# A change to a kernel

A Trainium2 kernel in raw Bass. Each change is traced through the code before it is run; then its result is given, and at the end why.

## The inputs

From the reference program:

~~~python
kernel_name = 'mk_adj_resnorm_d2_adj_r2_21b5a4'
_drawn_inputs = setup_inputs
def setup_inputs(seed: int=0):
    np.random.seed(seed)
    _w = jnp.asarray
    def _rec_inputs():
        import jax
        import jax.numpy as jnp
        _gk = jax.random.key(seed)
        x = -0.0005207 + 1.001 * jax.random.normal(jax.random.fold_in(_gk, 1), (4096, 128), jnp.float32)
        _a = jax.random.bernoulli(jax.random.fold_in(_gk, 2), 0.00390625, (4096, 4096))
        _a = jnp.logical_or(_a, jnp.swapaxes(_a, -1, -2))
        _a = jnp.logical_or(_a, jnp.eye(4096, dtype=bool))
        adj = _a.astype(jnp.int32)
        return (x, adj)
    x, adj = _rec_inputs()
    def _L0_gnn_setup():
        import jax, jax.numpy as jnp
        import numpy as np
        N, IN_DIM, OUT_DIM = (4096, 128, 128)
        NEG_INF = -1000000000.0
        key = jax.random.key(seed)
        k1, k2, k3, k4 = jax.random.split(key, 4)
        X = jax.random.normal(k1, (N, IN_DIM), dtype=jnp.float32)
        A = jax.random.randint(k2, (N, N), 0, 2).astype(jnp.int32)
        W_fc = jax.random.normal(k3, (IN_DIM, OUT_DIM), dtype=jnp.float32) * (1.0 / np.sqrt(IN_DIM))
        b_fc = jnp.zeros((OUT_DIM,), dtype=jnp.float32)
        w_att = jax.random.normal(k4, (2 * OUT_DIM,), dtype=jnp.float32) * (1.0 / np.sqrt(2 * OUT_DIM))
        b_att = jnp.zeros((), dtype=jnp.float32)
        return {'X': X, 'A': A, 'W_fc': W_fc, 'b_fc': b_fc, 'w_att': w_att, 'b_att': b_att}
    _L0_gnn_all = _L0_gnn_setup()
    _L0_gnn_in = {k: v for k, v in _L0_gnn_all.items() if k in ('W_fc', 'b_fc', 'w_att', 'b_att')}
    del _L0_gnn_all
    def _L1_gnn_setup():
        import jax, jax.numpy as jnp
        import numpy as np
        N = 4096
        D = 128
        NEG_SLOPE = 0.01
        MASK_VAL = -1000000000000.0
        key = jax.random.key(seed)
        k1, k2, k3, k4 = jax.random.split(key, 4)
        x = jax.random.normal(k1, (N, D), dtype=jnp.float32)
        adj = jax.random.randint(k2, (N, N), 0, 2, dtype=jnp.int32)
        W = jax.random.normal(k3, (D, D), dtype=jnp.float32) * (1.0 / np.sqrt(D))
        a = jax.random.normal(k4, (2 * D, 1), dtype=jnp.float32) * (1.0 / np.sqrt(2 * D))
        return {'x': x, 'adj': adj, 'W': W, 'a': a}
    _L1_gnn_all = _L1_gnn_setup()
    _L1_gnn_in = {k: v for k, v in _L1_gnn_all.items() if k in ('W', 'a')}
    del _L1_gnn_all
    return {'x': x, 'adj': adj, 'L0_gnn_W_fc': _L0_gnn_in['W_fc'], 'L0_gnn_b_fc': _L0_gnn_in['b_fc'], 'L0_gnn_w_att': _L0_gnn_in['w_att'], 'L0_gnn_b_att': _L0_gnn_in['b_att'], 'L1_gnn_W': _L1_gnn_in['W'], 'L1_gnn_a': _L1_gnn_in['a']}
def setup_inputs(seed=0):
    import zlib
    import numpy as np
    out = dict(_drawn_inputs(seed))
    spreads = {'L0_gnn_b_fc': (0.0, 0.1)}
    factors = {}
    for name, (base, spread) in spreads.items():
        noise = np.random.default_rng([zlib.crc32(name.encode()), seed]).standard_normal(out[name].shape)
        drawn = base * np.exp(spread * noise) if base else spread * noise
        out[name] = jnp.asarray(drawn.astype(out[name].dtype))
    for name, factor in factors.items():
        out[name] = (out[name] * factor).astype(out[name].dtype)
    return out
~~~

## The kernel

This version passes the check below. Parts that the changes do not touch are left out, as marked.

~~~python
from contextlib import ExitStack
import concourse.bass as bass
from concourse import mybir
F32 = mybir.dt.float32
BF16 = mybir.dt.bfloat16
FP8 = mybir.dt.float8e4
U8 = mybir.dt.uint8
U16 = mybir.dt.uint16
I32 = mybir.dt.int32
ALU = mybir.AluOpType
ACT = mybir.ActivationFunctionType
AX = mybir.AxisListType
P = 128
N = 4096
D = 128
TILES = N // P
PAIRS = TILES // 2
CHUNKS = 4
CW = N // CHUNKS
PARTS = 3
GROUP = 4
GROUPS = TILES // GROUP
BANK = 512
# ... lines 24 to 32 left out
def layer_one(nc, keep, x_rows, adj_rows, w_fc, b_fc, w_att, b_att, w_gat, a_gat):
    store, x_sb, sd1, lsum, sd0, w_out, ident = (keep[n] for n in (
        "store", "x_sb", "sd1", "lsum", "sd0", "w_out", "ident"))
    with ExitStack() as ctx:
        sb = lambda name, shape, dt: ctx.enter_context(nc.sbuf_tensor(name, shape, dt))
        sem = lambda name: ctx.enter_context(nc.semaphore(name))
        parts = sb("parts", [P, TILES, PARTS, D + 1], BF16)
        adj_sb = sb("adj_sb", [P, CHUNKS, CW], I32)
        mask8 = sb("mask8", [P, 2, N], U8)
        stage = sb("stage", [P, 2, N], U8)
        ident16 = sb("ident16", [P, P], BF16)
        att_col = sb("att_col", [P, 2], F32)
        gat_col = sb("gat_col", [P, 2], F32)
        w0sd = sb("w0sd", [P, 2], F32)
        bias_row = sb("bias_row", [P, D], F32)
        avec = sb("avec", [P, 3, D], F32)
        dconst = sb("dconst", [P, 2], F32)
# ... lines 50 to 87 stand in the diff
        ident_ready, ident16_ready, consts_ready = sem("ident_ready"), sem("ident16_ready"), sem("consts_ready")
        pool_step = sem("pool_step")
        bias_added = sem("bias_added")
        w_turned, w_copied, reps_ready, w_made = sem("w_turned"), sem("w_copied"), sem("reps_ready"), sem("w_made")
        w0sd_ready = sem("w0sd_ready")
        dconst_ready, prep_step = sem("dconst_ready"), sem("prep_step")
        x_turned, xT_ready, h_ready, e_in_ready, e_ready = (sem(n) for n in (
            "x_turned", "xT_ready", "h_ready", "e_in_ready", "e_ready"))
        g_ready, hi_ready, rest_ready, mid_ready, parts_ready = (sem(n) for n in (
# ... lines 97 to 105 stand in the diff
            for g in range(4):
                sp.dma_start(x_sb[:, 8 * g:8 * g + 8, :].rearrange("p (q b) f -> p q (b f)", b=2),
                             x_rows[:, 4 * g:4 * g + 4, :]).then_inc(x_landed[g], 16)
            def load(q, first=False):
                for b in range(2):
                    for c in range(CHUNKS):
                        if not (first and b == 0):
                            sp.wait_ge(chunk_done, q * 2 * CHUNKS + (b - 1) * CHUNKS + c + 1)
                        sp.dma_start(adj_sb[:, c, :],
                                     adj_rows[q, b, :, c * CW:(c + 1) * CW]).then_inc(adj_landed[c], 16)
            load(0, first=True)
            with sp.Fori(1, PAIRS) as q:
                load(q)
        @block.gpsimd
        def _(pool):
            nc.gpsimd.memset(ident[:, :], 0.0).then_inc(pool_step, 1)
            pool.wait_ge(pool_step, 1)
            nc.gpsimd.affine_select(out=ident[:, :], in_=ident[:, :], compare_op=ALU.not_equal, fill=1.0,
                                    base=0, pattern=[[-1, P]], channel_multiplier=1).then_inc(ident_ready, 1)
            pool.wait_ge(ident_ready, 1)
# ... lines 126 to 137 stand in the diff
            act.dma_start(w1, w_gat).then_inc(w_landed, 16)
            with nc.allow_non_contiguous_dma(reason="256 single values"):
                act.dma_start(att_col[:, :], w_att.rearrange("(s d) -> d s", s=2)).then_inc(w_small_landed, 16)
                act.dma_start(gat_col[:, :], a_gat.rearrange("(s d) o -> d (s o)", s=2)).then_inc(w_small_landed, 16)
            act.dma_start(bias_row[:, :], b_fc.rearrange("(o d) -> o d", o=1).to_broadcast([P, D])
                          ).then_inc(w_small_landed, 16)
# ... lines 144 to 170 stand in the diff
                    act.wait_ge(sums_ready, t - 1)
                nc.scalar.copy(stage[:, s, :].bitcast(U16),
                               turned[:, s].rearrange("p q l -> p (q l)").bitcast(U16)).then_inc(staged, 1)
# ... lines 174 to 199 stand in the diff
            def link(ins):
                steps[0] += 1
                ins.then_inc(prep_step, 1)
                dve.wait_ge(prep_step, steps[0])
            dve.wait_ge(w_small_landed, 16 * 5)
            nc.vector.tensor_copy(gat_rep, gat_col[:, :].rearrange("p (s o) -> p s o", o=1).to_broadcast([P, 2, P]))
            dve.wait_ge(ident_ready, 1)
            nc.vector.tensor_copy(last_rep, ident[:, P - 1:P].to_broadcast([P, P])).then_inc(reps_ready, 1)
            link(nc.vector.tensor_tensor(att_row, att_row, bias_row[:, :].rearrange("p (o d) -> p o d", o=1)
                                         .to_broadcast([P, 2, D]), ALU.mult))
            link(nc.vector.tensor_reduce(dconst[:, :], att_row, AX.X, ALU.add))
# ... lines 211 to 217 stand in the diff
                if free and c == 0:
# ... lines 219 to 244 stand in the diff
                def step(ins):
                    n[0] += 1
                    ins.then_inc(tile_step, 1)
                def stepped():
                    dve.wait_ge(tile_step, STEPS * t + n[0])
                n = [0]
                dve.wait_ge(sums_ready, t + 1)
                nc.vector.tensor_reduce(sums[:, :], acc[:, s, 0:PARTS * (D + 1)].rearrange(
                    "p (c f) -> p f c", c=PARTS), AX.X, ALU.add).then_inc(acc_drained, 1)
                cvt(0)
                dve.wait_ge(acc_drained, t + 1)
                step(nc.vector.tensor_scalar(held_l[:, :], sums[:, D:D + 1], TINY, None, ALU.max))
                cvt(1)
                stepped()
                step(nc.vector.reciprocal(linv[:, :], held_l[:, :]))
                nc.vector.tensor_copy(lsum[:, bass.ds(t, 1)], held_l[:, :])
                cvt(2)
                stepped()
                xt = x_sb[:, bass.ds(t, 1), :].rearrange("p o f -> p (o f)")
                step(nc.vector.scalar_tensor_tensor(out=y[:, :], in0=sums[:, 0:D], scalar=linv[:, :], in1=xt,
                                                    op0=ALU.mult, op1=ALU.add))
                stepped()
                step(nc.vector.bn_stats(stats[:, :], y[:, :]))
# ... lines 268 to 276 stand in the diff
                                             avec[:, :, :], ALU.mult))
                stepped()
                nc.vector.tensor_reduce(sd1[:, bass.ds(t, 1), :].rearrange("p o c -> p (o c)"), prod[:, :, :],
                                        AX.X, ALU.add)
            def pair(q, first=False, last=False):
                if first:
                    for c in range(CHUNKS):
                        convert(2, 0, c, True)
                else:
                    finish(2 * q - 1, 1, (lambda c: None) if last else (lambda c: convert(2 * q + 2, 0, c, True)))
                finish(2 * q, 0, (lambda c: None) if last else (lambda c: convert(2 * q + 3, 1, c, True)))
            dve.wait_ge(bias_added, GROUPS)
            pair(0, first=True)
            with dve.Fori(1, PAIRS - 1) as q:
                pair(q)
            pair(PAIRS - 1, last=True)
# ... lines 293 to 309 stand in the diff
                if g >= 2:
                    pe.wait_ge(xT_ready, g - 1)
# ... lines 312 to 333 stand in the diff
                for c in range(CHUNKS):
                    pe.wait_ge(chunk_done, CHUNKS * t + c + 1)
                    rows = mask8[:, s, c * CW:(c + 1) * CW].bitcast(BF16)
                    for n in range(PAIRS // CHUNKS):
                        if ahead and c == CHUNKS - 1 and n == PAIRS // CHUNKS - 1:
                            ahead()
                        last = nc.tensor.transpose(turned[:, s, c * (PAIRS // CHUNKS) + n, :],
                                                   rows[:, n * P:(n + 1) * P], ident16[:, :])
                last.then_inc(mask_turned, 1)
            def ready(t, free):
                pe.wait_ge(staged, t + 1)
                if free:
                    pe.wait_ge(acc_drained, t - 1)
            def aggregate(s):
                for j in range(TILES):
                    last = nc.tensor.matmul(acc[:, s, 0:PARTS * (D + 1)],
                                            stage[:, s, (j // 2) * 2 * P + j % 2:(j // 2 + 1) * 2 * P:2].bitcast(FP8),
                                            parts[:, j, :, :].rearrange("p c f -> p (c f)"),
# ... lines 352 to 365 stand in the diff
                pair(q)
            pair(PAIRS - 1, last=True)
def layer_two(nc, keep, out_rows):
    store, x1, sd1, lsum, sd0, w_out, ident, flag = (keep[n] for n in (
        "store", "x_sb", "sd1", "lsum", "sd0", "w_out", "ident", "flag"))
    HALF = N // 2
    HT = TILES // 2
    with ExitStack() as ctx:
        sb = lambda name, shape, dt: ctx.enter_context(nc.sbuf_tensor(name, shape, dt))
        sem = lambda name: ctx.enter_context(nc.semaphore(name))
        grow = sb("grow", [P, N], F32)
        ring = sb("ring", [P, 2, 2, HALF], F32)
        held = sb("held", [P, TILES, 3], F32)
        src = sb("src", [P, TILES], F32)
        fac = sb("fac", [P, TILES], F32)
        low = sb("low", [P, TILES], F32)
        nlow = sb("nlow", [P, TILES], F32)
        minus1 = sb("minus1", [P, 1], F32)
        eps = sb("eps2", [P, 1], F32)
# ... lines 385 to 388 left out
        linv = sb("linv2", [P, GROUPS, GROUP], F32)
        stats = sb("stats2", [P, TILES, 6], F32)
        mv = sb("mv2", [P, TILES, 2], F32)
        rstd = sb("rstd2", [P, TILES], F32)
        shift = sb("shift2", [P, TILES], F32)
        accs = ctx.enter_context(nc.psum_tensor("accs", [P, 8, BANK], F32))
        sumsT = grow
        y = ring[:, :, :, :].rearrange("p a b (t f) -> p (a b t) f", f=D)
        consts_ready, held_ready, exps_ready, nlow_ready, bad_ready, bad_step = (sem(n) for n in (
            "consts_ready2", "held_ready", "exps_ready", "nlow_ready", "bad_ready", "bad_step"))
        bad_summed, flag_ready, spread, grow_ready = (sem(n) for n in ("bad_summed", "flag_ready", "spread", "grow_ready"))
        feats_ready, excess_ready, weights_ready, used, feats_used = (sem(n) for n in (
            "feats_ready", "excess_ready", "weights_ready", "used", "feats_used"))
        acc_done, sums_even, sums_odd, projected, linv_ready, exp_ready, z_ready, y_ready = (sem(n) for n in (
            "acc_done", "sums_even", "sums_odd", "projected", "linv_ready", "exp_ready", "z_ready", "y_ready"))
        chain, var_ready, std_ready, norm_ready, out_act, out_dve, out_done = (sem(n) for n in (
# ... lines 405 to 407 left out
        def _(pool):
            nc.gpsimd.memset(minus1[:, :], -1.0).then_inc(consts_ready, 1)
            nc.gpsimd.memset(eps[:, :], EPS).then_inc(consts_ready, 1)
            nc.gpsimd.memset(ones[:, :], 1.0).then_inc(consts_ready, 1)
            for g in range(GROUPS):
                pool.wait_ge(z_ready, g + 1)
                yg = y[:, GROUP * g:GROUP * (g + 1), :]
                nc.gpsimd.tensor_tensor(yg, yg, x1[:, GROUP * g:GROUP * (g + 1), :], ALU.add).then_inc(y_ready, 1)
        @block.sync
        def _(sp):
            for g in range(GROUPS):
# ... lines 419 to 422 left out
                sp.dma_start(out_rows[:, 2 * g:2 * g + 2, :],
                             y[:, GROUP * g:GROUP * (g + 1), :].rearrange("p (q b) f -> p q (b f)", b=2)
                             ).then_inc(out_done, 16)
            sp.wait_ge(out_done, 16 * GROUPS)
        @block.scalar
        def _(act):
            act.wait_ge(held_ready, 1)
            nc.scalar.activation(src[:, :], held[:, :, 0], ACT.Exp, scale=0.99).then_inc(exps_ready, 1)
            nc.scalar.activation(fac[:, :], held[:, :, 1], ACT.Exp, scale=0.99).then_inc(exps_ready, 1)
            nc.scalar.activation(low[:, :], held[:, :, 1], ACT.Exp, scale=0.01).then_inc(exps_ready, 1)
            for c in range(0, 8, 2):
                act.wait_ge(spread, c + 1)
                nc.scalar.copy(grow[:, c * BANK:(c + 1) * BANK], accs[:, c, :]).then_inc(grow_ready, 1)
            act.wait_ge(grow_ready, 8)
            act.wait_ge(consts_ready, 3)
            act.wait_ge(nlow_ready, 1)
            def excess(j, u, first):
                if not first:
                    act.wait_ge(used, 2 * (j - 2) + 2)
                nc.scalar.activation(feats[:, u, 0:D - 1], x1[:, bass.ds(j, 1), 0:D - 1].rearrange("p o f -> p (o f)"),
                                     ACT.Identity, bias=nlow[:, bass.ds(j, 1)], scale=low[:, bass.ds(j, 1)])
                nc.scalar.copy(feats[:, u, D - 1:D], low[:, bass.ds(j, 1)]).then_inc(feats_ready, 1)
                for h in range(2):
                    nc.scalar.activation(ring[:, u, h, :], grow[:, h * HALF:(h + 1) * HALF], ACT.Relu,
                                         bias=minus1[:, :], scale=fac[:, bass.ds(j, 1)]).then_inc(excess_ready, 1)
            for u in range(2):
                excess(u, u, True)
            with act.Fori(1, PAIRS) as q:
                for u in range(2):
                    excess(2 * q + u, u, False)
            for c in range(0, 8, 2):
                act.wait_ge(acc_done, c + 1)
                nc.scalar.copy(sumsT[:, c * BANK:(c + 1) * BANK], accs[:, c, :]).then_inc(sums_even, 1)
            for g in range(GROUPS):
                act.wait_ge(linv_ready, g + 1)
                for n in range(GROUP):
                    last = nc.scalar.activation(y[:, GROUP * g + n, :], accs[:, 2 * (g % 4) + n // 2, 256 * (n % 2):256 * (n % 2) + D],
                                                ACT.Exp, scale=linv[:, g, n:n + 1])
                last.then_inc(exp_ready, 1)
            act.wait_ge(var_ready, 1)
            nc.scalar.activation(rstd[:, :], mv[:, :, 1], ACT.Sqrt, bias=eps[:, :]).then_inc(std_ready, 1)
            act.wait_ge(norm_ready, 1)
            for g in range(0, GROUPS, 2):
                for t in range(GROUP * g, GROUP * (g + 1)):
                    last = nc.scalar.activation(y[:, t, :], y[:, t, :], ACT.Identity, bias=shift[:, t:t + 1],
                                                scale=rstd[:, t:t + 1])
                last.then_inc(out_act, 1)
        @block.vector
        def _(dve):
# ... lines 472 to 481 left out
            nc.vector.tensor_reduce(bad1[:, :], bad[:, :], AX.X, ALU.add).then_inc(bad_ready, 1)
# ... lines 483 to 485 left out
            for c in range(1, 8, 2):
                dve.wait_ge(spread, c + 1)
                nc.vector.tensor_copy(grow[:, c * BANK:(c + 1) * BANK], accs[:, c, :]).then_inc(grow_ready, 1)
            dve.wait_ge(bad_summed, 1)
            nc.vector.tensor_copy(flag[0:1, :], accs[0:1, 7, 0:1]).then_inc(flag_ready, 1)
            def weigh(j, q, u):
                for h in range(2):
# ... lines 493 to 495 left out
                    nc.vector.scalar_tensor_tensor(out=r, in0=r, scalar=1.0, in1=m, op0=ALU.add, op1=ALU.mult
                                                   ).then_inc(weights_ready, 1)
            with dve.Fori(0, PAIRS) as q:
                for u in range(2):
                    weigh(2 * q + u, q, u)
            for c in range(1, 8, 2):
                dve.wait_ge(acc_done, c + 1)
                nc.vector.tensor_copy(sumsT[:, c * BANK:(c + 1) * BANK], accs[:, c, :]).then_inc(sums_odd, 1)
            steps = [0]
            def link(ins):
                steps[0] += 1
                ins.then_inc(chain, 1)
                dve.wait_ge(chain, steps[0])
            def statistics(g):
                dve.wait_ge(y_ready, g + 1)
                for t in range(GROUP * g, GROUP * (g + 1)):
                    last = nc.vector.bn_stats(stats[:, t, :], y[:, t, :])
                link(last)
                for t in range(GROUP * g, GROUP * (g + 1)):
                    last = nc.vector.bn_aggr(mv[:, t, :], stats[:, t, :])
                return last
            def invert(g):
                dve.wait_ge(projected, g + 1)
                pr = accs[:, 2 * (g % 4):2 * (g % 4) + 2, :].rearrange("p a (b c) -> p (a b) c", b=2)
                link(nc.vector.tensor_scalar(linv[:, g, :], pr[:, :, D], TINY, None, ALU.max))
                nc.vector.reciprocal(linv[:, g, :], linv[:, g, :]).then_inc(linv_ready, 1)
                return pr
            prs = [invert(0)]
            for g in range(GROUPS):
                if g + 1 < GROUPS:
                    prs.append(invert(g + 1))
                dve.wait_ge(exp_ready, g + 1)
                yg = y[:, GROUP * g:GROUP * (g + 1), :]
                link(nc.vector.tensor_scalar(yg, yg, 1.0, -1.0, ALU.min, ALU.add))
                for n in range(GROUP):
                    last = nc.vector.scalar_tensor_tensor(out=y[:, GROUP * g + n, :], in0=prs[g][:, n, 0:D],
                                                          scalar=linv[:, g, n:n + 1], in1=y[:, GROUP * g + n, :],
# ... lines 533 to 536 left out
            statistics(GROUPS - 1).then_inc(var_ready, 1)
            dve.wait_ge(std_ready, 1)
            link(nc.vector.reciprocal(rstd[:, :], rstd[:, :]))
            nc.vector.scalar_tensor_tensor(out=shift[:, :], in0=mv[:, :, 0], scalar=-1.0, in1=rstd[:, :], op0=ALU.mult,
                                           op1=ALU.mult).then_inc(norm_ready, 1)
            dve.wait_ge(norm_ready, 1)
            for g in range(1, GROUPS, 2):
                for t in range(GROUP * g, GROUP * (g + 1)):
                    last = nc.vector.tensor_scalar(y[:, t, :], y[:, t, :], rstd[:, t:t + 1], shift[:, t:t + 1],
                                                   ALU.mult, ALU.add)
                last.then_inc(out_dve, 1)
        @block.tensor
        def _(pe):
            pe.wait_ge(exps_ready, 1)
            for c in range(8):
                for n in range(GROUP):
                    t = c * GROUP + n
                    last = nc.tensor.matmul(accs[:, c, n * P:(n + 1) * P], src[:, t:t + 1].to_broadcast([P, P]),
                                            ident[:, :], start=True, stop=True)
# ... lines 556 to 558 left out
            pe.wait_ge(consts_ready, 3)
            nc.tensor.matmul(accs[0:1, 7, 0:1], bad1[:, :], ones[:, :], start=True, stop=True).then_inc(bad_summed, 1)
            pe.wait_ge(flag_ready, 1)
            def aggregate(j, u, first=False, last=False):
                for h in range(2):
# ... lines 564 to 566 left out
                    for c in range(4):
                        ins = nc.tensor.matmul(accs[:, 4 * h + c, :], feats[:, u, :], ring[:, u, h, c * BANK:(c + 1) * BANK],
                                               start=first, stop=last)
# ... lines 570 to 573 left out
            aggregate(0, 0, first=True)
            aggregate(1, 1)
            with pe.Fori(1, PAIRS - 1) as q:
# ... lines 577 to 580 left out
            for g in range(GROUPS):
# ... lines 582 to 589 left out
                for n in range(GROUP):
                    t = GROUP * g + n
                    last = nc.tensor.matmul(accs[:, 2 * (g % 4) + n // 2, 256 * (n % 2):256 * (n % 2) + D + 1],
                                            sumsT[:, t * P:(t + 1) * P], w_out[:, :], start=True, stop=True)
                last.then_inc(projected, 1)
def general_layer(nc, ident, flag, x_sb, h_sb, adj, out, w, bias, att_row, b_att, masked, leaky):
    tag = f"general{int(leaky)}_"
    with ExitStack() as ctx:
        sb = lambda name, shape, dt: ctx.enter_context(nc.sbuf_tensor(name, shape, dt))
        sem = lambda name: ctx.enter_context(nc.semaphore(name))
        w_sb, bias_sb, b_att_sb = sb(tag + "w", [P, D], F32), sb(tag + "bias", [P, D], F32), sb(tag + "b_att", [P, 1], F32)
# ... lines 601 to 603 left out
        xt, xT, ht = sb(tag + "xt", [P, D], F32), sb(tag + "xT", [P, P], F32), sb(tag + "ht", [P, D], F32)
# ... lines 605 to 607 left out
        weightsT = sb(tag + "wT", [P, 2, GROUP * P], F32)
        y, z = sb(tag + "y", [P, D], F32), sb(tag + "z", [P, D], F32)
        mean, var, std = sb(tag + "mean", [P, 1], F32), sb(tag + "var", [P, 1], F32), sb(tag + "std", [P, 1], F32)
        eps = sb(tag + "eps", [P, 1], F32)
        ps = ctx.enter_context(nc.psum_tensor(tag + "ps", [P, 6, BANK], F32))
        x_ps, h_ps, row_ps, sum_ps, turn_ps = ps[:, 0, 0:P], ps[:, 1, 0:D], ps[:, 2, 0:P], ps[:, 3, 0:D], ps[:, 4:6, :]
        (landed, xt_ready, xt_turned, xT_ready, h_done, sd_ready, row_made, row_ready, adj_landed, adj_read,
         max_ready, exp_done, turned, turned_out, summed, low_ready, low_exp, var_ready, std_ready, tile_done, out_done,
         one, two, consts_ready) = (sem(tag + n) for n in (
             "landed", "xt_ready", "xt_turned", "xT_ready", "h_done", "sd_ready", "row_made", "row_ready", "adj_landed",
             "adj_read", "max_ready", "exp_done", "turned", "turned_out", "summed", "low_ready", "low_exp", "var_ready",
             "std_ready", "tile_done", "out_done", "one", "two", "consts_ready"))
        LOADS = 2 + (bias is not None) + (b_att is not None)
        ONE, TWO = 4, 13 + 2 * leaky
        block = ctx.enter_context(nc.Block())
        @block.sync
        def _(sp):
            with sp.If(sp.value_load(flag[0:1, 0:1]) != 0):
                sp.dma_start(w_sb[:, :], w).then_inc(landed, 16)
                sp.dma_start(att_sb[:, :, :].rearrange("p s d -> p (s d)"), att_row.to_broadcast([P, 2 * D])
                             ).then_inc(landed, 16)
                if bias is not None:
                    sp.dma_start(bias_sb[:, :], bias.to_broadcast([P, D])).then_inc(landed, 16)
                if b_att is not None:
                    sp.dma_start(b_att_sb[:, :], b_att.to_broadcast([P, 1])).then_inc(landed, 16)
                sp.dma_start(adj_t[:, :], adj[0]).then_inc(adj_landed, 16)
                with sp.Fori(1, TILES) as t:
# ... lines 635 to 641 left out
        def _(pool):
            with pool.If(pool.value_load(flag[0:1, 0:1]) != 0):
                last = nc.gpsimd.memset(eps[:, :], EPS)
                if bias is None:
                    last = nc.gpsimd.memset(bias_sb[:, :], 0.0)
                if b_att is None:
                    last = nc.gpsimd.memset(b_att_sb[:, :], 0.0)
                last.then_inc(consts_ready, 1)
        @block.scalar
        def _(act):
            with act.If(act.value_load(flag[0:1, 0:1]) != 0):
                act.wait_ge(landed, 16 * LOADS)
                act.wait_ge(consts_ready, 1)
                with act.Fori(0, TILES) as t:
                    act.wait_ge(xt_turned, t + 1)
                    nc.scalar.copy(xT[:, :], x_ps).then_inc(xT_ready, 1)
                    act.wait_ge(row_made, t + 1)
                    nc.scalar.copy(d_row[:, bass.ds(t * P, P)], row_ps).then_inc(row_ready, 1)
                with act.Fori(0, TILES) as t:
                    act.wait_ge(max_ready, t + 1)
                    nc.scalar.activation(logit[:, :], logit[:, :], ACT.Exp, bias=neg_max[:, :]).then_inc(exp_done, 1)
                    for g in range(GROUPS):
                        act.wait_ge(turned, GROUPS * t + g + 1)
                        nc.scalar.copy(weightsT[:, g % 2, :], turn_ps[:, g % 2, :]).then_inc(turned_out, 1)
                    if leaky:
                        act.wait_ge(low_ready, t + 1)
                        nc.scalar.activation(z[:, :], z[:, :], ACT.Exp).then_inc(low_exp, 1)
                    act.wait_ge(var_ready, t + 1)
                    nc.scalar.activation(std[:, :], var[:, :], ACT.Sqrt, bias=eps[:, :], scale=1.0 / D
                                         ).then_inc(std_ready, 1)
        @block.tensor
        def _(pe):
            with pe.If(pe.value_load(flag[0:1, 0:1]) != 0):
                pe.wait_ge(landed, 16 * LOADS)
                with pe.Fori(0, TILES) as t:
                    pe.wait_ge(xt_ready, t + 1)
                    nc.tensor.transpose(x_ps, xt[:, :], ident[:, :]).then_inc(xt_turned, 1)
                    pe.wait_ge(xT_ready, t + 1)
                    nc.tensor.matmul(h_ps, xT[:, :], w_sb[:, :], start=True, stop=True).then_inc(h_done, 1)
                    pe.wait_ge(sd_ready, t + 1)
                    nc.tensor.matmul(row_ps, sd[:, 1:2].to_broadcast([P, P]), ident[:, :], start=True, stop=True
                                     ).then_inc(row_made, 1)
                with pe.Fori(0, TILES) as t:
                    def turn(g):
                        if g == 0:
                            pe.wait_ge(exp_done, t + 1)
                        for n in range(GROUP):
                            j = GROUP * g + n
                            last = nc.tensor.transpose(turn_ps[:, g % 2, n * P:(n + 1) * P], logit[:, j * P:(j + 1) * P],
                                                       ident[:, :])
                        last.then_inc(turned, 1)
                    turn(0)
                    for g in range(GROUPS):
                        if g + 1 < GROUPS:
                            turn(g + 1)
                        pe.wait_ge(turned_out, GROUPS * t + g + 1)
                        for n in range(GROUP):
                            j = GROUP * g + n
# ... lines 700 to 703 left out
        def _(dve):
            def links(t, sem_, per_tile):
                n = [0]
                def link(ins):
                    n[0] += 1
                    ins.then_inc(sem_, 1)
                    dve.wait_ge(sem_, per_tile * t + n[0])
                return link
            with dve.If(dve.value_load(flag[0:1, 0:1]) != 0):
                dve.wait_ge(landed, 16 * LOADS)
                dve.wait_ge(consts_ready, 1)
                with dve.Fori(0, TILES) as t:
                    link = links(t, one, ONE)
# ... lines 717 to 719 left out
                    link(nc.vector.tensor_tensor(ht[:, :], h_ps, bias_sb[:, :], ALU.add))
                    nc.vector.tensor_copy(h_sb[:, bass.ds(t, 1), :].rearrange("p o f -> p (o f)"), ht[:, :])
                    link(nc.vector.tensor_tensor(prod[:, :, :], ht[:, :].rearrange("p (o f) -> p o f", o=1)
# ... lines 723 to 727 left out
                with dve.Fori(0, TILES) as t:
                    link = links(t, two, TWO)
# ... lines 730 to 760 left out
                    nc.vector.tensor_reduce(var[:, :], z[:, :], AX.X, ALU.add).then_inc(var_ready, 1)
                    dve.wait_ge(std_ready, t + 1)
                    nc.vector.reciprocal(std[:, :], std[:, :]).then_inc(tile_done, 1)
                    dve.wait_ge(tile_done, 2 * t + 1)
                    nc.vector.tensor_scalar(xt_, y[:, :], std[:, :], None, ALU.mult).then_inc(tile_done, 1)
def general_path(nc, ident, flag, x, adj, w_fc, b_fc, w_att, b_att, w_gat, a_gat, out):
    with ExitStack() as ctx:
        x_sb = ctx.enter_context(nc.sbuf_tensor("g_x", [P, TILES, D], F32))
# ... lines 769 to 781 left out
def build(nc, x, adj, w_fc, b_fc, w_att, b_att, w_gat, a_gat, out):
    x_rows, adj_rows, out_rows = views(x, adj, out)
    with ExitStack() as last, ExitStack() as ctx:
        keep = {}
        for name, shape, dt in (("ident", [P, P], F32), ("flag", [1, 1], I32)):
            keep[name] = last.enter_context(nc.sbuf_tensor(name, shape, dt))
        for name, shape, dt in (("sd1", [P, TILES, 3], F32),
                                ("lsum", [P, TILES], F32), ("sd0", [P, TILES, 2], F32), ("w_out", [P, D + 1], F32),
                                ("x_sb", [P, TILES, D], F32), ("store", [P, TILES, N], U8)):
            keep[name] = ctx.enter_context(nc.sbuf_tensor(name, shape, dt))
# ... lines 792 to 812 left out
~~~

## The check

Each version is built for the chip and then run in the instruction-level simulator with its race detector on. The run must end, and the outputs must be finite and agree with the reference within bounds. A version can fail by a data race, a semaphore race, a deadlock, NaN or inf, wrong values, a read of memory that it has not written, or a refusal by the build. The simulator fills memory that was never written with NaN and refuses most reads of bytes that still belong to an earlier tile.

## Change 1, to the kernel above

~~~diff
--- before.py
+++ after.py
@@ -50,38 +50,35 @@
         b_att_sb = sb("b_att_sb", [P, 1], F32)
         e_in = sb("e_in", [P, 2, GROUP], F32)
         eps = sb("eps", [P, 1], F32)
+        minus_half = sb("minus_half", [P, 1], F32)
         sums = sb("sums", [P, D + 1], F32)
         linv = sb("linv", [P, 1], F32)
         held_l = sb("held_l", [P, 1], F32)
         y = sb("y", [P, D], F32)
         stats = sb("stats", [P, 6], F32)
         mv = sb("mv", [P, 2], F32)
-        std = sb("std", [P, 1], F32)
+        var = sb("var", [P, 1], F32)
         rstd = sb("rstd", [P, 1], F32)
         prod = sb("prod", [P, 3, D], F32)
         def late(tile, at, shape):
             n = 1
-            for s in shape:
-                n *= s
+            for m in shape:
+                n *= m
             flat = store[:, tile, :].bitcast(F32)[:, at:at + n]
-            if len(shape) == 1:
-                return flat
-            return flat.rearrange("p (a c) -> p a c", a=shape[0])
-        xT = [late(TILES - 1 - s, 0, [GROUP * P]) for s in range(2)]
-        g32 = [late(TILES - 3 - s, 0, [GROUP, D + 1]) for s in range(2)]
-        wT = late(TILES - 5, 0, [2, P])
-        gat_rep = late(TILES - 5, 256, [2, P])
-        last_rep = late(TILES - 5, 512, [P])
-        att_row = late(TILES - 5, 640, [2, D])
-        w0, w1 = late(TILES - 6, 0, [D]), late(TILES - 6, D, [D])
+            return flat if len(shape) == 1 else flat.rearrange("p (a c) -> p a c", a=shape[0])
+        xT = [late(TILES - 1 - n, 0, [GROUP * P]) for n in range(2)]
+        g32 = [late(TILES - 3 - n, 0, [GROUP, D + 1]) for n in range(3)]
+        wT, gat_rep = late(TILES - 6, 0, [2, P]), late(TILES - 6, 256, [2, P])
+        last_rep, att_row = late(TILES - 6, 512, [P]), late(TILES - 6, 640, [2, D])
+        w0, w1 = late(TILES - 7, 0, [D]), late(TILES - 7, D, [D])
         turned = ctx.enter_context(nc.psum_tensor("turned", [P, 2, PAIRS, P], BF16))
         acc = ctx.enter_context(nc.psum_tensor("acc", [P, 2, BANK], F32))
         hps = ctx.enter_context(nc.psum_tensor("hps", [P, 2, BANK], F32))
-        spare = [turned[:, n // 2, :, :].rearrange("p q l -> p (q l)").bitcast(F32)[:, BANK * (n % 2):BANK * (n % 2 + 1)]
-                 for n in range(4)]
+        spare = [turned[:, 1, :, :].rearrange("p q l -> p (q l)").bitcast(F32)[:, BANK * n:BANK * (n + 1)]
+                 for n in range(2)]
         wT_ps, w0sd_ps = spare[0][:, 0:256], spare[0][:, 256:258]
-        avec_ps, last_ps = spare[2][:, 0:256], spare[2][:, 256:384]
-        sd_ps = [spare[2 * s + 1][:, 0:2 * GROUP].rearrange("p (t c) -> p t c", c=2) for s in range(2)]
+        avec_ps, last_ps = spare[1][:, 0:256], spare[1][:, 256:384]
+        sd_ps = [spare[n][:, 384:384 + 2 * GROUP].rearrange("p (t c) -> p t c", c=2) for n in range(2)]
         x_landed = [sem(f"x_landed{g}") for g in range(4)]
         w_landed, w_small_landed = sem("w_landed"), sem("w_small_landed")
         adj_landed = [sem(f"adj_landed{c}") for c in range(CHUNKS)]
@@ -97,9 +94,9 @@
             "g_ready", "hi_ready", "rest_ready", "mid_ready", "parts_ready"))
         chunk_done, mask_turned, staged, stored, sums_ready = (sem(n) for n in (
             "chunk_done", "mask_turned", "staged", "stored", "sums_ready"))
-        acc_drained, tile_step, var_ready, std_ready = (sem(n) for n in (
-            "acc_drained", "tile_step", "var_ready", "std_ready"))
-        STEPS = 7
+        acc_drained, tile_step, var_ready, var_step, rstd_ready, w_read = (sem(n) for n in (
+            "acc_drained", "tile_step", "var_ready", "var_step", "rstd_ready", "w_read"))
+        STEPS = 6
         block = ctx.enter_context(nc.Block())
         @block.sync
         def _(sp):
@@ -126,12 +123,24 @@
             nc.gpsimd.tensor_copy(ident16[:, :], ident[:, :]).then_inc(ident16_ready, 1)
             nc.gpsimd.memset(eps[:, :], EPS).then_inc(consts_ready, 1)
             nc.gpsimd.memset(avec[:, 2, :], 1.0 / D).then_inc(consts_ready, 1)
+            nc.gpsimd.memset(minus_half[:, :], -0.5).then_inc(consts_ready, 1)
+            for g in range(GROUPS):
+                pool.wait_ge(hi_ready, g + 1)
+                nc.gpsimd.tensor_tensor(g32[g % 3], g32[g % 3], parts[:, GROUP * g:GROUP * (g + 1), 0, :],
+                                        ALU.subtract).then_inc(rest_ready, 1)
             pool.wait_ge(w_small_landed, 16 * 5)
-            for g in range(GROUPS):
-                pool.wait_ge(x_turned, g + 1)
+            pool.wait_ge(x_turned, GROUPS)
+            for g in range(GROUPS):
                 xg = x_sb[:, GROUP * g:GROUP * (g + 1), :]
                 nc.gpsimd.tensor_tensor(xg, xg, bias_row[:, :].rearrange("p (o d) -> p o d", o=1).to_broadcast(
                     [P, GROUP, D]), ALU.add).then_inc(bias_added, 1)
+            def root(t):
+                pool.wait_ge(var_ready, t + 1)
+                nc.gpsimd.tensor_tensor(var[:, :], mv[:, 1:2], eps[:, :], ALU.add).then_inc(var_step, 1)
+                pool.wait_ge(var_step, t + 1)
+                nc.gpsimd.tensor_tensor(rstd[:, :], var[:, :], minus_half[:, :], ALU.pow).then_inc(rstd_ready, 1)
+            with pool.Fori(0, TILES) as t:
+                root(t)
         @block.scalar
         def _(act):
             act.dma_start(w0, w_fc).then_inc(w_landed, 16)
@@ -144,27 +153,22 @@
             act.dma_start(b_att_sb[:, :], b_att.to_broadcast([P, 1])).then_inc(w_small_landed, 16)
             act.dma_start(att_row.rearrange("p s d -> p (s d)"),
                           w_att.rearrange("(o d) -> o d", o=1).to_broadcast([P, 2 * D])).then_inc(w_small_landed, 16)
-            act.wait_ge(w_turned, 1)
-            nc.scalar.copy(wT.rearrange("p a c -> p (a c)"), wT_ps).then_inc(w_copied, 1)
-            act.wait_ge(w_made, 1)
-            nc.scalar.copy(w0sd[:, :], w0sd_ps).then_inc(w0sd_ready, 1)
-            act.wait_ge(dconst_ready, 1)
             def turn_out(g):
                 act.wait_ge(x_turned, g + 1)
                 if g >= 2:
                     act.wait_ge(h_ready, g - 1)
                 nc.scalar.copy(xT[g % 2], acc[:, g % 2, :]).then_inc(xT_ready, 1)
-            turn_out(0)
-            for g in range(GROUPS):
-                if g + 1 < GROUPS:
-                    turn_out(g + 1)
+            def exp_logits(g):
                 act.wait_ge(e_in_ready, g + 1)
-                nc.scalar.activation(g32[g % 2][:, :, D], e_in[:, g % 2, :], ACT.Exp).then_inc(e_ready, 1)
+                if g >= 3:
+                    act.wait_ge(parts_ready, g - 2)
+                nc.scalar.activation(g32[g % 3][:, :, D], e_in[:, g % 2, :], ACT.Exp).then_inc(e_ready, 1)
+            def first_part(g):
                 act.wait_ge(g_ready, g + 1)
-                nc.scalar.copy(parts[:, GROUP * g:GROUP * (g + 1), 0, :], g32[g % 2]).then_inc(hi_ready, 1)
+                nc.scalar.copy(parts[:, GROUP * g:GROUP * (g + 1), 0, :], g32[g % 3]).then_inc(hi_ready, 1)
+            def middle_part(g):
                 act.wait_ge(rest_ready, g + 1)
-                nc.scalar.copy(parts[:, GROUP * g:GROUP * (g + 1), 1, :], g32[g % 2]).then_inc(mid_ready, 1)
-            act.wait_ge(consts_ready, 1)
+                nc.scalar.copy(parts[:, GROUP * g:GROUP * (g + 1), 1, :], g32[g % 3]).then_inc(mid_ready, 1)
             def stage_mask(t, s, free):
                 act.wait_ge(mask_turned, t + 1)
                 if free:
@@ -174,26 +178,35 @@
             def store_mask(t, s):
                 nc.scalar.copy(store[:, bass.ds(t, 1), :].rearrange("p t n -> p (t n)").bitcast(U16),
                                turned[:, s].rearrange("p q l -> p (q l)").bitcast(U16)).then_inc(stored, 1)
-            def root(t):
-                act.wait_ge(var_ready, t + 1)
-                nc.scalar.activation(std[:, :], mv[:, 1:2], ACT.Sqrt, bias=eps[:, :]).then_inc(std_ready, 1)
             def pair(q, first=False, last=False):
                 stage_mask(2 * q + 1, 1, not first)
-                if not first:
-                    root(2 * q - 1)
                 store_mask(2 * q + 1, 1)
                 if not last:
                     stage_mask(2 * q + 2, 0, True)
-                root(2 * q)
-                if not last:
                     store_mask(2 * q + 2, 0)
-            stage_mask(0, 0, False)
+            act.wait_ge(w_turned, 1)
+            nc.scalar.copy(wT.rearrange("p a c -> p (a c)"), wT_ps).then_inc(w_copied, 1)
+            turn_out(0)
+            act.wait_ge(w_made, 1)
+            nc.scalar.copy(w0sd[:, :], w0sd_ps).then_inc(w0sd_ready, 1)
+            turn_out(1)
+            exp_logits(0)
+            for g in range(GROUPS):
+                if g + 1 < GROUPS:
+                    exp_logits(g + 1)
+                first_part(g)
+                if g + 2 < GROUPS:
+                    turn_out(g + 2)
+                if g >= 1:
+                    middle_part(g - 1)
+                if g == GROUPS - 2:
+                    stage_mask(0, 0, False)
+            middle_part(GROUPS - 1)
             store_mask(0, 0)
             pair(0, first=True)
             with act.Fori(1, PAIRS - 1) as q:
                 pair(q)
             pair(PAIRS - 1, last=True)
-            root(TILES - 1)
         @block.vector
         def _(dve):
             steps = [0]
@@ -211,7 +224,7 @@
             nc.vector.tensor_tensor(dconst[:, 0:1], dconst[:, 0:1], b_att_sb[:, :], ALU.add).then_inc(dconst_ready, 1)
             dve.wait_ge(w_made, 1)
             nc.vector.tensor_copy(avec[:, 0:2, :], avec_ps.rearrange("p (s d) -> p s d", s=2))
-            nc.vector.tensor_tensor(w_out[:, 0:D], w1, last_ps, ALU.subtract)
+            nc.vector.tensor_tensor(w_out[:, 0:D], w1, last_ps, ALU.subtract).then_inc(w_read, 1)
             nc.vector.tensor_copy(w_out[:, D:D + 1], ident[:, P - 1:P]).then_inc(consts_ready, 1)
             def convert(t, s, c, free):
                 dve.wait_ge(adj_landed[c], 16 * (t + 1))
@@ -219,26 +232,34 @@
                     dve.wait_ge(mask_turned, t - 1)
                 nc.vector.tensor_scalar(mask8[:, s, c * CW:(c + 1) * CW], adj_sb[:, c, :], 0.0, float(MASK_BYTE),
                                         ALU.is_gt, ALU.mult).then_inc(chunk_done, 1)
-            for g in range(GROUPS):
+            def logits(g):
+                dve.wait_ge(h_ready, g + 1)
                 gs = slice(GROUP * g, GROUP * (g + 1))
-                dve.wait_ge(h_ready, g + 1)
                 link(nc.vector.tensor_tensor(sd0[:, gs, :], sd_ps[g % 2], dconst[:, :].rearrange(
                     "p (o c) -> p o c", o=1).to_broadcast([P, GROUP, 2]), ALU.add))
                 if g >= 2:
                     dve.wait_ge(e_ready, g - 1)
                 nc.vector.tensor_scalar(e_in[:, g % 2, :], sd0[:, gs, 1], LIMIT, -LIMIT, ALU.min, ALU.max
                                         ).then_inc(e_in_ready, 1)
-                if g == 5:
-                    for c in range(CHUNKS):
-                        convert(0, 0, c, False)
+            def last_part(g):
+                dve.wait_ge(mid_ready, g + 1)
+                gs = slice(GROUP * g, GROUP * (g + 1))
+                nc.vector.tensor_tensor(parts[:, gs, 2, :], g32[g % 3], parts[:, gs, 1, :], ALU.subtract
+                                        ).then_inc(parts_ready, 1)
+            logits(0)
+            for g in range(GROUPS):
+                if g + 1 < GROUPS:
+                    logits(g + 1)
                 dve.wait_ge(e_ready, g + 1)
-                gg = g32[g % 2]
+                gg = g32[g % 3]
                 nc.vector.tensor_tensor(gg[:, :, 0:D], hps[:, g % 2, :].rearrange("p (t d) -> p t d", t=GROUP),
                                         gg[:, :, D:D + 1].to_broadcast([P, GROUP, D]), ALU.mult).then_inc(g_ready, 1)
-                dve.wait_ge(hi_ready, g + 1)
-                nc.vector.tensor_tensor(gg, gg, parts[:, gs, 0, :], ALU.subtract).then_inc(rest_ready, 1)
-                dve.wait_ge(mid_ready, g + 1)
-                nc.vector.tensor_tensor(parts[:, gs, 2, :], gg, parts[:, gs, 1, :], ALU.subtract).then_inc(parts_ready, 1)
+                if g >= 2:
+                    last_part(g - 2)
+                if g >= GROUPS - CHUNKS:
+                    convert(0, 0, g - (GROUPS - CHUNKS), False)
+            last_part(GROUPS - 2)
+            last_part(GROUPS - 1)
             for c in range(CHUNKS):
                 convert(1, 1, c, False)
             def finish(t, s, cvt):
@@ -268,9 +289,7 @@
                 stepped()
                 cvt(3)
                 nc.vector.bn_aggr(mv[:, :], stats[:, :]).then_inc(var_ready, 1)
-                dve.wait_ge(std_ready, t + 1)
-                step(nc.vector.reciprocal(rstd[:, :], std[:, :]))
-                stepped()
+                dve.wait_ge(rstd_ready, t + 1)
                 step(nc.vector.tensor_scalar(xt, y[:, :], mv[:, 0:1], rstd[:, :], ALU.subtract, ALU.mult))
                 stepped()
                 step(nc.vector.tensor_tensor(prod[:, :, :], x_sb[:, bass.ds(t, 1), :].to_broadcast([P, 3, D]),
@@ -293,17 +312,6 @@
             finish(TILES - 1, 1, lambda c: None)
         @block.tensor
         def _(pe):
-            pe.wait_ge(w_landed, 32)
-            pe.wait_ge(ident_ready, 1)
-            nc.tensor.transpose(wT_ps[:, 0:P], w0, ident[:, :])
-            nc.tensor.transpose(wT_ps[:, P:2 * P], w1, ident[:, :]).then_inc(w_turned, 1)
-            pe.wait_ge(w_copied, 1)
-            pe.wait_ge(reps_ready, 1)
-            nc.tensor.matmul(w0sd_ps, wT[:, 0, :], att_col[:, :], start=True, stop=True)
-            for s in range(2):
-                nc.tensor.matmul(avec_ps[:, s * D:(s + 1) * D], gat_rep[:, s, :], wT[:, 1, :], start=True, stop=True)
-            nc.tensor.matmul(last_ps, last_rep, w1, start=True, stop=True).then_inc(w_made, 1)
-            pe.wait_ge(w0sd_ready, 1)
             def turn_x(g):
                 if g % 2 == 0:
                     pe.wait_ge(x_landed[g // 2], 16)
@@ -312,22 +320,6 @@
                 for n in range(GROUP):
                     last = nc.tensor.transpose(acc[:, g % 2, n * P:(n + 1) * P], x_sb[:, GROUP * g + n, :], ident[:, :])
                 last.then_inc(x_turned, 1)
-            turn_x(0)
-            for g in range(GROUPS):
-                if g + 1 < GROUPS:
-                    turn_x(g + 1)
-                pe.wait_ge(xT_ready, g + 1)
-                if g >= 2:
-                    pe.wait_ge(g_ready, g - 1)
-                for n in range(GROUP):
-                    nc.tensor.matmul(hps[:, g % 2, n * D:(n + 1) * D], xT[g % 2][:, n * P:(n + 1) * P], w0,
-                                     start=True, stop=True)
-                    last = nc.tensor.matmul(sd_ps[g % 2][:, n, :], xT[g % 2][:, n * P:(n + 1) * P], w0sd[:, :],
-                                            start=True, stop=True)
-                last.then_inc(h_ready, 1)
-            pe.wait_ge(e_in_ready, GROUPS)
-            pe.wait_ge(consts_ready, 3)
-            pe.wait_ge(ident16_ready, 1)
             def turn_mask(t, s, free, ahead=None):
                 if free:
                     pe.wait_ge(stored, t - 1)
@@ -352,14 +344,49 @@
                                             start=(j == 0), stop=(j == TILES - 1))
                 last.then_inc(sums_ready, 1)
             def pair(q, first=False, last=False):
-                turn_mask(2 * q + 1, 1, not first, ahead=lambda: ready(2 * q, not first))
+                if first:
+                    ready(0, False)
+                else:
+                    turn_mask(2 * q + 1, 1, True, ahead=lambda: ready(2 * q, True))
                 aggregate(0)
                 if last:
                     ready(2 * q + 1, True)
                 else:
                     turn_mask(2 * q + 2, 0, True, ahead=lambda: ready(2 * q + 1, not first))
                 aggregate(1)
+            pe.wait_ge(w_landed, 32)
+            pe.wait_ge(ident_ready, 1)
+            nc.tensor.transpose(wT_ps[:, 0:P], w0, ident[:, :])
+            nc.tensor.transpose(wT_ps[:, P:2 * P], w1, ident[:, :]).then_inc(w_turned, 1)
+            turn_x(0)
+            turn_x(1)
+            pe.wait_ge(w_copied, 1)
+            pe.wait_ge(reps_ready, 1)
+            nc.tensor.matmul(w0sd_ps, wT[:, 0, :], att_col[:, :], start=True, stop=True)
+            for c in range(2):
+                nc.tensor.matmul(avec_ps[:, c * D:(c + 1) * D], gat_rep[:, c, :], wT[:, 1, :], start=True, stop=True)
+            nc.tensor.matmul(last_ps, last_rep, w1, start=True, stop=True).then_inc(w_made, 1)
+            for g in range(GROUPS):
+                pe.wait_ge(xT_ready, g + 1)
+                if g >= 2:
+                    pe.wait_ge(g_ready, g - 1)
+                for n in range(GROUP):
+                    nc.tensor.matmul(hps[:, g % 2, n * D:(n + 1) * D], xT[g % 2][:, n * P:(n + 1) * P], w0,
+                                     start=True, stop=True)
+                if g == 0:
+                    pe.wait_ge(w0sd_ready, 1)
+                elif g == 1:
+                    pe.wait_ge(w_read, 1)
+                for n in range(GROUP):
+                    last = nc.tensor.matmul(sd_ps[g % 2][:, n, :], xT[g % 2][:, n * P:(n + 1) * P], w0sd[:, :],
+                                            start=True, stop=True)
+                last.then_inc(h_ready, 1)
+                if g + 2 < GROUPS:
+                    turn_x(g + 2)
+            pe.wait_ge(ident16_ready, 1)
             turn_mask(0, 0, False)
+            pe.wait_ge(e_in_ready, GROUPS)
+            turn_mask(1, 1, False)
             pe.wait_ge(parts_ready, GROUPS)
             pair(0, first=True)
             with pe.Fori(1, PAIRS - 1) as q:
~~~

### Trace

1. Hunks in order.
 - Buffers: adds `minus_half`, turns `std` into `var`, gives `g32` three slots (store tiles 29, 28, 27), and moves `wT`/`gat_rep`/`last_rep`/`att_row` to tile 26 and `w0`/`w1` to tile 25. `spare` becomes the two banks of `turned[:, 1]`.
 - Semaphores: `std_ready` goes; `var_step`, `rstd_ready`, `w_read` arrive; `STEPS` is 6.
 - Pool: takes the first subtraction (`rest_ready`), later bias adds, and `root` by `ALU.pow`.
 - ACT: loses `root` and the waits on `dconst_ready` and `consts_ready`; its group loop is software-pipelined.
 - DVE: `logits`/`last_part` are pipelined, with `convert(0, 0, ...)` spread over g = 4..7; `finish` waits on `rstd_ready`.
 - PE: the preparation moves, `turn_x` runs two ahead, and `turn_mask(1, 1)` comes before `pair(0)`.

2. Space. `late` spans: g32 takes 4·129 = 516 of 1024 floats; tile 26 ends at 640 + 256 = 896; tile 25 ends at 256. Per partition: store 131072, x_sb 16384, parts 24768, adj 16384, mask8 and stage 16384 make 204992. `ident` 512, `ident16` 256, keep's small tensors 1284, `flag` 4, and layer one's rest (`bias_row` 512, `avec` 1536, `sums` 516, `y` 512, `prod` 1536, and 124 of small columns) make 211784, under about 212,800. Added bytes: four before padding. It fits.

3. PSUM banks. `turned` slot 0 is banks 0-1, slot 1 banks 2-3, `acc` 4-5, `hps` 6-7. Bank 2: `wT_ps` (0:256), `w0sd_ps` (256:258), `sd_ps[0]` (384:392). Bank 3: `avec_ps`, `last_ps`, `sd_ps[1]`. Does PE write a bank that another engine is reading?
 - PE writes `w0sd_ps` after `w_copied`.
 - Group 0 writes `sd_ps[0]` after `w0sd_ready`, so after ACT's read of bank 2.
 - Group 1 writes bank 3 after `w_read`, so after DVE's reads of `avec_ps` and `last_ps`.
 - Group 2 waits for `g_ready` 1, which DVE raises after the linked adds of `logits(0)` and `logits(1)`. Group 3 waits for 2, after `logits(2)`.
 - `turn_mask(0, 0)` uses banks 0-1 only; `turn_mask(1, 1)` waits for `e_in_ready` 8.
 Each projection is a single start/stop matmul, so clearing a bank's bits loses no partial sum, as the Trainium skill's PSUM page has it. The banks close.

4. Group pipeline, first trips. ACT: `turn_out(0)`, w0sd, `turn_out(1)`, `exp_logits(0)`. PE has issued `turn_x(0)` and `turn_x(1)`, group 0 raises `h_ready` to 1, and DVE's `logits(0)` raises `e_in_ready` to 1. At ACT g=0: `exp_logits(1)`, `first_part(0)`, `turn_out(2)`, the last needing `x_turned` 3 and `h_ready` 1. No circle.
 Middle: `exp_logits(3)` at ACT g=2 needs `parts_ready` 1. DVE's g=2 trip raises it after `logits(3)`, `e_ready` 3 and `mid_ready` 1, and ACT did `middle_part(0)` at g=1. It closes, and it also protects g32 slot 0.
 Last: `stage_mask(0, 0)` at ACT g=6 needs `mask_turned` 1, so `chunk_done` 4, so DVE's g=7. That needs `e_ready` 8 (given at g=6) and `mid_ready` 6 (`middle_part(5)`, earlier in g=6). It closes too.

5. Mask pipeline. `pair(0)` on PE: `staged` 1, aggregate tile 0, `turn_mask(2, 0)` with `stored` 1 and `chunk_done` 12, `staged` 2, aggregate tile 1. ACT's `pair(0)` needs `mask_turned` 2, already raised by the early `turn_mask(1, 1)`. At q=7, `ready(14)` needs `staged` 15 and `acc_drained` 13; both come from the previous pair's work. At q=15, ACT stages and stores tile 31, and PE aggregates 30 and 31. No deadlock. Tiles 25-31 of `store` are overwritten long after `parts_ready` 8.

6. `finish`: steps are max, reciprocal, fused multiply-add, bn_stats, normalise, product: six, equal to `STEPS`. `mv` goes to Pool by `var_ready` t+1, `var` is self-waited by `var_step` t+1, and `rstd` returns by `rstd_ready` t+1. DVE rewrites `mv` only after that wait, and Pool rewrites `rstd` only after the next `var_ready`, which follows DVE's stepped work. Trips: 32 on each side.

7. Is the pow legal on Pool? All operands are fp32 SBUF `[P, 1]`; the Trainium skill does not say whether that op is accepted there. It remains a modest risk.

8. Removed waits. `consts_ready` now has no waiter in this layer. Who orders `avec[:, 2]`, `eps`, `minus_half`? Pool writes them before its `rest_ready` increments. Those feed `mid_ready`, `parts_ready`, `sums_ready` and back to `var_ready`. A later Pool completion covers each core's earlier share, so DVE's and Pool's reads are ordered.

9. The other removed wait is `act.wait_ge(dconst_ready, 1)`. The writer is DVE: `nc.vector.tensor_tensor(dconst[:, 0:1], dconst[:, 0:1], b_att_sb[:, :], ALU.add).then_inc(dconst_ready, 1)`, not wrapped in `link`. The reader is also DVE: `logits(0)` takes `dconst[:, :]`. What waits stand between? `w_made` and `h_ready` 1.
 - `w_made`: PE waited for `w_landed`, `w_copied`, `reps_ready`. `reps_ready` is raised by the `last_rep` copy, before `dconst` is made.
 - `h_ready` 1: PE waited for `xT_ready` 1 and `w0sd_ready` 1, both from ACT, which now waits only for `w_turned`, `x_turned` and `w_made`.
 - `w_read`, a DVE increment after `dconst`, is waited for only at group 1.
 Formerly ACT's wait stood before `turn_out(0)`, so `xT_ready` and `h_ready` carried the order. No semaphore path now runs from this write to the group 0 read.

10. Does queue order on DVE close it? The Trainium skill's VectorE page says the drain does not make a same-engine read-after-write safe, and that a semaphore or one intervening DVE op removes the stale read as measured. Three DVE ops stand between (`avec`, two for `w_out`), so the values would probably be right on silicon. A detector that goes by semaphores still has no edge. The kernel waits on its own DVE semaphores even across intervening ops: `cvt(0)` before `dve.wait_ge(acc_drained, t + 1)`, and `cvt(1)` before `stepped()`. Intervening work is thus not relied on there. Later groups are ordered through `w_read`.

11. Weighing. Deadlock, banks, slots and counts close. The pow operand is a small build risk. The fault that stands on every schedule is the unwaited DVE write and read of `dconst[:, 0:1]` at `logits(0)`, left by the removal of ACT's wait on `dconst_ready`. The expected report is a data race on `dconst`; a pass requires the detector to accept order within the Vector queue.

Verdict before the run: it fails with a data race (chance of passing: 27 in 100).

### Result

The version failed with a data race.

~~~text
RaceCondition: Single-core race (core 0)
READ(dconst) without proper synchronization with prior op WRITE(dconst) which is DVE instruction #5, but this READ is only synchronized with DVE instructions through #4.
Prior Instruction I-335 : DVE TensorTensor wait:S[prep_step]>=2 out=[dt.float32@dconst_set:[[2, 128], [1, 1]]] in=[dt.float32@dconst_set:[[2, 128], [1, 1]], dt.float32@b_att_sb_set:[[1, 128], [1, 1]]] op=AluOpType.add  update:S[dconst_ready]++1
Current Instruction I-341 : DVE TensorTensor wait:S[h_ready]>=1 out=[dt.float32@sd0_set:[[64, 128], [1, 8]]] in=[dt.float32@turned_set+1408:[[2048, 128], [1, 8]], dt.float32@dconst_set:[[2, 128], [0, 4], [1, 2]]] op=AluOpType.add  update:S[prep_step]++1
~~~

## Trying a fix

Step 9 found this fault: the message's READ, I-341, is the `sd0` add of `logits(0)`, waiting only for `h_ready` 1. The WRITE, I-335, is DVE instruction #5 and raises `dconst_ready`; the read is synchronised through #4. One DVE wait before `logits(0)` supplies the edge.

~~~diff
--- before.py
+++ after.py
@@ -247,4 +247,5 @@
                 nc.vector.tensor_tensor(parts[:, gs, 2, :], g32[g % 3], parts[:, gs, 1, :], ALU.subtract
                                         ).then_inc(parts_ready, 1)
+            dve.wait_ge(dconst_ready, 1)
             logits(0)
             for g in range(GROUPS):
~~~

The added wait orders the write of `dconst[:, 0:1]` before every `logits` read. Its increment comes from an earlier DVE instruction that waits for nothing after it, so it adds no circle; no count and no byte changes. The remaining risk is a second fault behind the first: the values of `ALU.pow` on Pool, or an order in `finish` or the mask pipeline that the stopped run had not reached. The traced counts there close, so a pass is likely. Chance of passing: 86 in 100.

The patched version passed the check.

The pass confirms that the added wait cures the fault: it supplies the order that `logits(0)` lacked, and no second fault showed behind it. The patch keeps the whole change, with ACT still free of the wait on `dconst_ready`. DVE gives up only starting `logits(0)` before that increment arrives. The patched version was not run on a chip.

## Why change 1 failed

The rule behind the message is that queue order on DVE does not by itself synchronise a read with a prior write. The Trainium skill's VectorE page likewise says that the drain does not make a same-engine read-after-write safe. Before the change, ACT's wait on `dconst_ready` stood before `turn_out(0)`, so `xT_ready` and `h_ready` carried the order to DVE.

On a chip, harm is unlikely: three DVE operations stand between, and that page measured one as enough to remove the stale read. This pair was not run there.

The trace in hindsight. The trace's forecast of a data race on `dconst` was right, and step 9 decided it. Step 10 correctly counted three intervening DVE operations and correctly declined to treat them as synchronisation.

Step 7's doubt about `ALU.pow` on Pool is settled for this check, since the patched version keeps that line and passes. The closures on banks, slots and counts agree with that pass; the message's offset 1408 is 1024 + 384, the place that step 3 gives `sd_ps[0]`. Step 8's claim that `consts_ready` has no waiter in this layer holds: every line of `layer_one` is printed or stands in the diff, and no wait on it is left there.

To carry over. When a change removes a wait, find every pair of conflicting accesses, on two engines or on one, whose only semaphore path ran through that wait, and check the first trip apart from the later ones.
